# A change to a kernel

A Trainium2 kernel in raw Bass. Each change is traced through the code before it is run; then its result is given, and at the end why.

## The inputs

From the reference program:

~~~python
kernel_name = 'mk_decoder_postln_d1_seqx_r8_5469e0'
~~~

The reference program's inputs, by name, type and shape:

~~~text
x: float32 [16, 64, 512]
ctx_4096: float32 [16, 64, 512]
L0_attn_Wq: float32 [512, 512]
L0_attn_Wk: float32 [512, 128]
L0_attn_Wv: float32 [512, 128]
L0_attn_Wo: float32 [512, 512]
L0_xattn_Wq: float32 [512, 64]
L0_xattn_Wkv: float32 [1024, 64]
L0_xattn_Wout: float32 [64, 512]
L0_xattn_b_out: float32 [64]
L0_xattn_g: float32 [1, 64, 1]
L0_ffn_gate_w: float32 [16, 512]
L0_ffn_bias: float32 [16]
L0_ffn_Wg: float32 [16, 256, 512]
L0_ffn_Wu: float32 [16, 256, 512]
L0_ffn_Wd: float32 [16, 512, 256]
L0_ffn_Sg: float32 [256, 512]
L0_ffn_Su: float32 [256, 512]
L0_ffn_Sd: float32 [512, 256]
~~~

## The kernel

This version passes the check below. Parts that the changes do not touch are left out, as marked.

~~~python
from contextlib import ExitStack
import concourse.bass as bass
import concourse.mybir as mybir
import numpy as np
F32, F16, BF16, U32 = mybir.dt.float32, mybir.dt.float16, mybir.dt.bfloat16, mybir.dt.uint32
ALU = mybir.AluOpType
ACT = mybir.ActivationFunctionType
AX = mybir.AxisListType
B, S, H = 16, 64, 512
PAIRS = B // 2
HC = H // 128
NHQ, NHKV, D = 32, 8, 16
REP = NHQ // NHKV
NKV = NHKV * D
# ... lines 15 to 17 left out
WS = 64.0
NEG = -1e30
LANES, SUBS = 96, 2
# ... lines 21 to 28 left out
def due(count):
    return not isinstance(count, int) or count > 0
def decoder_layer(nc, d):
    ctx = ExitStack()
    with ctx:
        def sb(name, shape, dt=F32):
            return ctx.enter_context(nc.sbuf_tensor(name, shape, dt))
        pairs_stack = ExitStack()
        def sb_pairs(name, shape, dt=F32):
            return pairs_stack.enter_context(nc.sbuf_tensor(name, shape, dt))
        def sem(name):
            return ctx.enter_context(nc.semaphore(name))
        ident = sb("ident", [128, 128])
# ... lines 42 to 46 left out
        score = sb("score", [128, PAIRS, E])
# ... lines 48 to 54 stand in the diff
        wqkv_h = sb_pairs("wqkv_h", [128, HC, 768], F16)
        wqkv_l = sb_pairs("wqkv_l", [128, HC, 768], F16)
        wo = sb_pairs("wo", [128, REP, H])
# ... lines 58 to 72 left out
        x_st = sb_pairs("x_st", [128, H])
# ... lines 74 to 76 left out
        qk_cos = sb_pairs("qk_cos", [128, NHQ + NHKV, 2, 8])
# ... lines 78 to 88 stand in the diff
        st1 = sb_pairs("st1", [128, 6])
# ... lines 90 to 99 left out
        k_e = sb_pairs("k_e", [128, 2, H])
# ... lines 101 to 104 left out
        qsum = sb_pairs("qsum", [128, 8, XH])
# ... lines 106 to 113 stand in the diff
        oc = sb_pairs("oc", [128, H])
# ... lines 115 to 121 left out
        x2_st = sb_pairs("x2_st", [128, H])
# ... lines 123 to 142 stand in the diff
        s_kx, s_kxs, s_m, s_krec, s_mts = (sem(n) for n in ("s_kx", "s_kxs", "s_m", "s_krec", "s_mts"))
        s_qmm, s_qmax, s_qsub, s_qexp, s_qsum, s_qrec = (sem(n) for n in ("s_qmm", "s_qmax", "s_qsub", "s_qexp", "s_qsum", "s_qrec"))
        s_qnorm, s_qtr, s_xq = (sem(n) for n in ("s_qnorm", "s_qtr", "s_xq"))
        s_fin, s_oc, s_osq, s_var, s_vln, s_rst = (sem(n) for n in ("s_fin", "s_oc", "s_osq", "s_var", "s_vln", "s_rst"))
        s_ln2, s_rs2, s_x2st, s_x2t, s_xfh, s_xfl, s_gate, s_score = (
            sem(n) for n in ("s_ln2", "s_rs2", "s_x2st", "s_x2t", "s_xfh", "s_xfl", "s_gate", "s_score"))
        s_y2 = sem("s_y2")
        s_zero, s_ldsh, s_x2w = sem("s_zero"), sem("s_ldsh"), sem("s_x2w")
        s_out = [sem(f"s_out{i}") for i in range(4)]
# ... lines 152 to 158 stand in the diff
            iteration(1, True, True, True)
# ... lines 160 to 166 left out
        def q_runs(j, u, lag, keys, prev):
            return keys if u - 2 - lag >= 0 else prev
        def k_tile(j, u):
            return (j, u - 1) if u >= 1 else (j - 1, 7)
# ... lines 171 to 177 stand in the diff
            @block.sync
            def _(sp):
# ... lines 180 to 183 left out
                def load_x(j):
                    if due(4 * j - 3):
                        sp.wait_ge(s_ln1, 4 * j - 3)
                    sp.dma_start(x_st[:], d["x"][bass.ds(j, 1)].rearrange("o p h -> (o p) h")).then_inc(s_ld_x, 16)
# ... lines 188 to 232 left out
            def _(pe):
                def qkv(j):
                    pe.wait_ge(s_xh, j + 1)
                    pe.wait_ge(s_xl, j + 1)
                    if due(j):
                        pe.wait_ge(s_ot, j)
                    if due(4 * j - 3):
                        pe.wait_ge(s_ln1, 4 * j - 3)
                    parts = [(xt_h, wqkv_h), (xt_h, wqkv_l), (xt_l, wqkv_h)]
                    for lo, n in ((0, 512), (512, 256)):
                        for i, (x, w) in enumerate(parts):
                            for c in range(HC):
                                mm = pe.matmul(pa[:, lo:lo + n], x[:, c, :], w[:, c, lo:lo + n],
                                               start=(i == 0 and c == 0), stop=(i == 2 and c == HC - 1))
                    mm.then_inc(s_qkv, 1)
# ... lines 248 to 298 stand in the diff
                    pe.wait_ge(s_wraw, 16 * len(RAW))
                    for h in range(XH):
                        for b in range(2):
                            mm = pe.matmul(pf[64 * b:64 * b + 64, 64 * h:64 * h + 64], wv_in[:, h, :], wout_in[:, h, :],
                                           start=True, stop=True)
                    mm.then_inc(s_setp, 1)
                def attention(j):
                    pe.wait_ge(s_wl, 2)
                    qkv(j)
                    setup()
# ... lines 309 to 318 stand in the diff
                    pe.wait_ge(s_seta, SETA)
                def k_product(j, u):
# ... lines 321 to 324 left out
                        pe.wait_ge(s_kexp, 8 * j + u)
# ... lines 326 to 337 stand in the diff
                    pe.wait_ge(s_ld_ct, 16 * (j + 1))
# ... lines 339 to 352 left out
                def q_product(j, u):
# ... lines 354 to 357 left out
                        pe.wait_ge(s_qsub, 8 * j + u)
# ... lines 359 to 370 stand in the diff
                    pe.wait_ge(s_xq, 8 * j + 8)
                    for t in range(4):
                        for b in range(2):
                            mm = pe.matmul(pf[64 * b:64 * b + 64, :], m_t[:, t, b, :], x_q[:, b, t, :],
                                           start=(t == 0), stop=(t == 3))
                    mm.then_inc(s_fin, 1)
                def variance(j):
                    pe.wait_ge(s_osq, j + 1)
                    pe.matmul(pf[:], onesbd[:], osq[:], start=True, stop=True).then_inc(s_var, 1)
# ... lines 380 to 394 left out
                def iteration(j, attend, keys, prev):
                    for u in range(8):
# ... lines 397 to 409 stand in the diff
                            if u == 0:
                                k_contract(j - 1)
                            if u == 2:
                                k_matrix(j - 1)
                            if u == 4:
                                final(j - 1)
                        if attend:
                            if u == 1:
                                qkv(j + 1)
# ... lines 419 to 434 stand in the diff
                                turn_x2(j - 1)
                            if u == 7:
                                gate(j - 1)
                        if attend and u == 7:
# ... lines 439 to 441 left out
            def _(act):
                def split_x(j):
# ... lines 444 to 446 left out
                    act.activation(xt_h[:], xt_st[:], ACT.Copy).then_inc(s_xh, 1)
                def values(j):
                    act.wait_ge(s_rope, 4 * j + 3)
                    if due(j):
                        act.wait_ge(s_pv, j)
                    for b in range(2):
                        for g in range(2):
                            act.activation(vbd[64 * g:64 * g + 64, b, :, g, :],
                                           pa[64 * b:64 * b + 64, 640:768].rearrange("p (a g d) -> p a g d", a=4, g=2)[:, :, g, :],
# ... lines 456 to 483 stand in the diff
                    act.wait_ge(s_rs1, 2 * j + 1)
                    act.activation(rstd1[:], ln1[:], ACT.Exp, scale=-0.5).then_inc(s_rs1, 1)
                def split_c(j, b):
# ... lines 487 to 489 left out
                    act.activation(cs[64 * b:64 * b + 64, b, :], ctx_st[64 * b:64 * b + 64, :], ACT.Copy).then_inc(s_ch, 1)
                def split_x1(j, b):
                    act.wait_ge(s_ln1, 4 * j + 4)
# ... lines 493 to 507 left out
                def k_out(j, u):
                    b, dt = u // 4, u % 4
                    act.wait_ge(s_ktr, 8 * j + u + 1)
                    if u == 0:
# ... lines 512 to 518 stand in the diff
                        act.wait_ge(s_m, j)
                    act.activation(kx[:], pf[:], ACT.Copy).then_inc(s_kxs, 1)
                def q_exp(j, u):
                    act.wait_ge(s_qsub, 8 * j + u + 1)
                    act.activation(q_e[:, u % 2, :], q_e[:, u % 2, :], ACT.Exp, scale=1 / WS).then_inc(s_qexp, 1)
                def q_tout(j, u):
                    b, nt = u // 4, u % 4
                    act.wait_ge(s_qtr, 8 * j + u + 1)
                    if u == 0:
# ... lines 528 to 534 stand in the diff
                        act.wait_ge(s_ln2, 4 * j - 3)
                    act.activation(oc[:], pf[:], ACT.Identity, bias=bc[:]).then_inc(s_oc, 1)
                    act.wait_ge(s_oc, j + 1)
                    act.activation(osq[:], oc[:], ACT.Square).then_inc(s_osq, 1)
                def root_o(j):
                    act.wait_ge(s_var, j + 1)
                    act.activation(ort[:], pf[:], ACT.Ln, bias=eps[:]).then_inc(s_vln, 1)
                    act.wait_ge(s_vln, j + 1)
                    act.activation(ort[:], ort[:], ACT.Exp, scale=-0.5).then_inc(s_rst, 1)
# ... lines 544 to 551 left out
                def score_out(j):
                    act.wait_ge(s_gate, j + 1)
                    act.activation(score[:, bass.ds(j, 1), :].rearrange("p o e -> p (o e)"), pf[:, 0:E], ACT.Copy,
                                   scale=-1 / WS).then_inc(s_score, 1)
                def setup():
                    act.wait_ge(s_wraw, 16 * len(RAW))
                    act.activation(xwq_h[:], xw_in[:, 0, :], ACT.Copy, scale=WS).then_inc(s_seta, 1)
                    act.activation(xwk_h[:], xw_in[:, 1, :], ACT.Copy, scale=-1.0).then_inc(s_seta, 1)
                    act.activation(gw_h[:], gw_in[:], ACT.Copy, scale=WS).then_inc(s_seta, 1)
                def attention(j):
                    split_x(j)
                    setup()
# ... lines 564 to 574 stand in the diff
                    split_x1(j, 0)
                    split_x1(j, 1)
                    act.wait_ge(s_setv, SETV)
                def iteration(j, attend, keys, prev):
                    for u in range(8):
                        qj, qu = q_tile(j, u, 0)
# ... lines 581 to 588 stand in the diff
                            k_out(*k_tile(j, u))
                        if prev:
# ... lines 591 to 613 left out
                        if attend:
                            if u == 1:
# ... lines 616 to 630 stand in the diff
                    act.activation(wqkv_h[:, c:c + 2, :], w_in[:, c:c + 2, :], ACT.Copy, scale=WS).then_inc(s_wh, 1)
                walk(act, attention, iteration)
            @block.vector
            def _(dve):
                def rotate(j):
                    dve.wait_ge(s_qkv, j + 1)
                    if due(j):
                        dve.wait_ge(s_qkt, j)
                    qk = pa[:, 0:H + NKV].rearrange("p (a b c) -> p a b c", b=2, c=8)
                    n = NHQ + NHKV
                    dve.tensor_tensor(qk_cos[:].rearrange("p a b c -> p a (b c)"), qk.rearrange("p a b c -> p a (b c)"),
                                      rope[:, 0, :].unsqueeze(1).to_broadcast([128, n, 16]), ALU.mult).then_inc(s_rope, 1)
                    for half in range(2):
                        dve.tensor_tensor(qk_sin[:, :, half, :], qk[:, :, 1 - half, :],
                                          rope[:, 1, 8 * half:8 * half + 8].unsqueeze(1).to_broadcast([128, n, 8]),
                                          ALU.mult).then_inc(s_rope, 1)
                    dve.wait_ge(s_rope, 4 * j + 3)
# ... lines 648 to 678 stand in the diff
                    dve.memset(pause[:], 0.0)
                    dve.bn_aggr(mv1[:], st1[:]).then_inc(s_ln1, 1)
                def norm1(j):
                    dve.wait_ge(s_rs1, 2 * j + 2)
                    dve.tensor_scalar(xres[:, bass.ds(j, 1), :].rearrange("p o h -> p (o h)"), y1[:], mv1[:, 0:1], rstd1[:],
                                      ALU.subtract, ALU.mult).then_inc(s_ln1, 1)
                def k_max(j, u):
# ... lines 686 to 688 left out
                    dve.tensor_reduce(kmx[:, u:u + 1], pk[:, 0:512], AX.X, ALU.min).then_inc(s_kmax, 1)
# ... lines 690 to 740 left out
                def setup():
                    dve.wait_ge(s_const, 16 * len(CONSTS))
                    dve.tensor_copy(mask_q[:], mask_q_in).then_inc(s_setv, 1)
                    dve.tensor_copy(mask_k[:], mask_k_in).then_inc(s_setv, 1)
                    dve.wait_ge(s_wraw, 16 * len(RAW))
                    dve.tensor_reduce(bmean[:], xvec[:, 2:2 + XD], AX.X, ALU.add).then_inc(s_setv, 1)
                    dve.wait_ge(s_seta, SETA)
                    for raw, hi, lo in ((xw_in[:, 0, :], xwq_h[:], xwq_l[:]), (gw_in[:], gw_h[:], gw_l[:])):
                        dve.scalar_tensor_tensor(lo, raw, WS, hi, ALU.mult, ALU.subtract).then_inc(s_setv, 1)
                    dve.scalar_tensor_tensor(xwk_l[:], xw_in[:, 1, :], -1.0, xwk_h[:], ALU.mult, ALU.subtract).then_inc(s_setv, 1)
                def setup_values():
# ... lines 752 to 760 stand in the diff
                                          pmean[rows, :].unsqueeze(2).to_broadcast([64, XH, XD]), ALU.subtract).then_inc(s_setv, 1)
                def attention(j):
                    setup()
                    rotate(j)
# ... lines 765 to 774 stand in the diff
                    for u in range(8):
                        qj, qu = q_tile(j, u, 0)
                        tj, tu = q_tile(j, u, 1)
                        if u == 0 and prev:
# ... lines 779 to 796 left out
                        if attend:
                            if u == 1:
                                rotate(j + 1)
# ... lines 800 to 817 stand in the diff
                                             ALU.mult, ALU.subtract).then_inc(s_wl, 1)
# ... lines 819 to 828 stand in the diff
                    pool.tensor_tensor(q, q, qrec[:, u, :].unsqueeze(2).to_broadcast([128, XH, XD]),
                                       ALU.mult).then_inc(s_qnorm, 1)
# ... lines 831 to 840 left out
                def split_c(j, b):
# ... lines 842 to 844 left out
                    pool.tensor_tensor(cs[64 - 64 * b:128 - 64 * b, b, :], ctx_st[64 * b:64 * b + 64, :],
                                       cs[64 * b:64 * b + 64, b, :], ALU.subtract).then_inc(s_cl, 1)
                def split_x1(j, b):
# ... lines 848 to 850 left out
                    pool.tensor_tensor(xs[64 - 64 * b:128 - 64 * b, b, :],
                                       xres[64 * b:64 * b + 64, bass.ds(j, 1), :].rearrange("p o h -> p (o h)"),
# ... lines 853 to 861 stand in the diff
                    pool.wait_ge(s_cl, 2 * j + 2)
# ... lines 863 to 866 left out
                def iteration(j, attend, keys, prev):
                    for u in range(8):
                        tj, tu = q_tile(j, u, 1)
# ... lines 870 to 881 left out
                        if keys and prev:
# ... lines 883 to 886 left out
                                split_c(j, 1)
# ... lines 888 to 895 stand in the diff
                                split_c(j + 1, 0)
                        if prev and u == 7:
# ... lines 898 to 903 stand in the diff
        z = sb("z", [128, 2, I])
# ... lines 905 to 921 left out
        ones = sb("ones", [128, 128], F16)
        sel = sb("sel", [128, PAIRS, E], F16)
        mask = sb("mask", [128, PAIRS, TOPK, E])
        top = sb("top", [128, PAIRS, 8])
# ... lines 926 to 974 left out
        PIECES = [(0, GUC // 2), (GUC // 2, GUC)]
# ... lines 976 to 982 left out
        with nc.Block() as block:
# ... lines 984 to 1034 left out
            def _(pe):
                def shared(tiles):
                    first, behind = tiles[0], tiles[-1] + 1
# ... lines 1038 to 1146 left out
            def _(act):
# ... lines 1148 to 1152 left out
                def shared(tiles):
                    first, behind = tiles[0], tiles[-1] + 1
# ... lines 1155 to 1170 left out
                def split_gu(s, piece):
                    lo, hi = PIECES[piece]
# ... lines 1173 to 1252 left out
            def _(dve):
# ... lines 1254 to 1358 left out
                def split_gu(s, piece):
                    lo, hi = PIECES[piece]
                    dve.scalar_tensor_tensor(w_l[:, s, lo:hi], gu_raw[:, s, lo:hi], WS, w_h[:, s, lo:hi],
                                             ALU.mult, ALU.subtract).then_inc(s_gul, 1)
                def split_x(h, sub):
                    hi = xg_h[:, h, :, LANES * sub:LANES * sub + LANES]
# ... lines 1365 to 1457 left out
def layouts(i):
# ... lines 1459 to 1462 left out
    wo = i["L0_attn_Wo"].reshape(NHKV, REP, D, H).transpose(1, 0, 2, 3).reshape(REP, 128, H)
# ... lines 1464 to 1468 left out
    ang = (np.arange(S, dtype=np.float32)[:, None] * inv[None, :]).astype(np.float32)
    cos, sin = np.cos(ang) / np.float32(WS), np.sin(ang) / np.float32(WS)
    rope = np.stack([np.concatenate([cos, cos], 1), np.concatenate([-sin, sin], 1)], 1)
    q = np.arange(S)
# ... lines 1473 to 1478 stand in the diff
    gu, down = gu.reshape(E + 1, 128, -1), down.reshape(E + 1, 128, -1)
    return {
        "wgu": c(gu[1:].reshape(E * 128, -1)), "wdn": c(down[1:].reshape(E * 128, -1)), "wsh": c(np.concatenate([gu[0], down[0]], 1)),
        "tri": np.triu(np.ones((128, 128), np.float16), 1),
# ... lines 1483 to 1488 left out
        "xw": c(np.stack([dup(i["L0_xattn_Wq"].T), dup(xwkv[:H].T)], 1)),
        "wv": c(xwkv[H:].reshape(XH, XD, XD).transpose(1, 0, 2)),
        "wout": c(i["L0_xattn_Wout"].T.reshape(XH, XD, XD).transpose(1, 0, 2)),
        "xvec": c(np.concatenate([dup(b[:, None]), dup(g[:, None]), np.broadcast_to(b, (128, XD))], 1)),
# ... lines 1493 to 1499 stand in the diff
def kernel(**inputs):
# ... lines 1501 to 1509 left out
~~~

## The check

Each version is built for the chip and then run in the instruction-level simulator with its race detector on. The run must end, and the outputs must be finite and agree with the reference within bounds. A version can fail by a data race, a semaphore race, a deadlock, NaN or inf, wrong values, a read of memory that it has not written, or a refusal by the build. The simulator fills memory that was never written with NaN and refuses most reads of bytes that still belong to an earlier tile.

## Change 1, to the kernel above

~~~diff
--- before.py
+++ after.py
@@ -48,7 +48,11 @@
         sh_raw_t = sb("sh_raw", [128, WEXP])
         before = sb("before", [128, E, E])
         rope = sb_pairs("rope", [128, 2, 16])
-        kmask = sb_pairs("kmask", [128, NHKV])
+        kmask = sb_pairs("kmask", [128, 2])
+        ones_gd = sb_pairs("ones_gd", [128, 2 * D])
+        identb = sb_pairs("identb", [128, 128], BF16)
+        pick_g = sb_pairs("pick_g", [128, 4, 128], BF16)
+        bias_t = sb_pairs("bias_t", [128, 512], BF16)
         mask_q = sb_pairs("mask_q", [128, 128], BF16)
         mask_k = sb_pairs("mask_k", [128, NHKV, S], BF16)
         onesbd = sb_pairs("onesbd", [128, 128])
@@ -78,11 +82,10 @@
         qk_sin = sb_pairs("qk_sin", [128, NHQ + NHKV, 2, 8])
         vbd = sb_pairs("vbd", [128, 2, 4, 2, D])
         q_t = sb_pairs("q_t", [128, 2, REP, S])
-        kbd = sb_pairs("kbd", [128, 2, NHKV, S])
-        prob = sb_pairs("prob", [128, 2, 16, S])
-        amax = sb_pairs("amax", [128, 2, 16])
-        asum = sb_pairs("asum", [128, 2, 16])
-        arec = sb_pairs("arec", [128, 2, 16])
+        kbd = sb_pairs("kbd", [128, 2, 2, S])
+        amax = sb_pairs("amax", [128, 2, 4, 4])
+        shift = sb_pairs("shift", [128, 2, 128, 2], BF16)
+        arec = sb_pairs("arec", [128, 512])
         prob_t = sb_pairs("prob_t", [128, 2, 4, 256])
         o_t = sb_pairs("o_t", [128, REP, 2, S])
         y1 = sb_pairs("y1", [128, H])
@@ -106,8 +109,9 @@
         qrec = sb_pairs("qrec", [128, 8, XH])
         q_e = sb_pairs("q_e", [128, 2, H])
         x_q = sb_pairs("x_q", [128, 2, 4, H])
-        mask_q_in = prob[:].rearrange("p b g m -> p (b g m)")[:, 0:128]
-        mask_k_in = prob[:, 1, 0:NHKV, :]
+        staged = prob_t[:].rearrange("p b g c -> p (b g c)")
+        mask_q_in, mask_k_in = staged[:, 0:128], staged[:, 128:640].rearrange("p (g m) -> p g m", m=S)
+        pick_in, bias_in = staged[:, 640:1152].rearrange("p (g m) -> p g m", m=128), staged[:, 1152:1664]
         zero = sb_pairs("zero", [128, H])
         w_in = k_t[:].rearrange("p b t c -> p (b t c)")[:, 0:HC * 768].rearrange("p (c n) -> p c n", c=HC)
         xw_in = x_q[:].rearrange("p b t c -> p (b t c)")[:, 0:2 * H].rearrange("p (c n) -> p c n", c=2)
@@ -123,20 +127,18 @@
         sh_raw = sh_raw_t[:]
         x2_rows = nc.dram_tensor("x2_rows", (B * S, H), F32, kind="Internal").ap()
         y_rows = nc.dram_tensor("y_rows", (TILES * LANES, H), F32, kind="Internal").ap()
-        pa = ctx.enter_context(nc.psum_tensor("pa", [128, 1536], F32))
-        pf = ctx.enter_context(nc.psum_tensor("pf", [128, 512], F32))
-        pk = ctx.enter_context(nc.psum_tensor("pk", [128, 1024], F32))
-        px = ctx.enter_context(nc.psum_tensor("px", [128, 1024], F32))
-        pgu = pk[:].rearrange("p (i c) -> p i c", i=2)
-        py = px[:].rearrange("p (i c) -> p i c", i=2)
-        pzt = pf[:, 0:256]
+        pa = pairs_stack.enter_context(nc.psum_tensor("pa", [128, 2048], F32))
+        pf = pairs_stack.enter_context(nc.psum_tensor("pf", [128, 512], F32))
+        pk = pairs_stack.enter_context(nc.psum_tensor("pk", [128, 512], F32))
+        px = pairs_stack.enter_context(nc.psum_tensor("px", [128, 512], F32))
+        pt = pairs_stack.enter_context(nc.psum_tensor("pt", [128, 512], F32))
         s_const, s_wraw, s_wqkv, s_wh, s_wl = (sem(n) for n in ("s_const", "s_wraw", "s_wqkv", "s_wh", "s_wl"))
-        s_setv, s_setp, s_seta = sem("s_setv"), sem("s_setp"), sem("s_seta")
+        s_setv, s_setp, s_seta, s_setg = sem("s_setv"), sem("s_setp"), sem("s_seta"), sem("s_setg")
         s_ld_xt, s_ld_x, s_ld_c, s_ld_ct = (sem(n) for n in ("s_ld_xt", "s_ld_x", "s_ld_c", "s_ld_ct"))
         s_xh, s_xl, s_qkv, s_rope, s_vbd = (sem(n) for n in ("s_xh", "s_xl", "s_qkv", "s_rope", "s_vbd"))
         s_qkt, s_qts, s_kbd, s_sc = (sem(n) for n in ("s_qkt", "s_qts", "s_kbd", "s_sc"))
-        s_amax, s_asub, s_aexp, s_asum, s_arec = (sem(n) for n in ("s_amax", "s_asub", "s_aexp", "s_asum", "s_arec"))
-        s_anorm, s_pt, s_pts, s_pv, s_ot, s_wo = (sem(n) for n in ("s_anorm", "s_pt", "s_pts", "s_pv", "s_ot", "s_wo"))
+        s_amax, s_shift, s_sht, s_bias, s_sct, s_aexp = (sem(n) for n in ("s_amax", "s_shift", "s_sht", "s_bias", "s_sct", "s_aexp"))
+        s_pv, s_aln, s_arec, s_ot, s_wo = (sem(n) for n in ("s_pv", "s_aln", "s_arec", "s_ot", "s_wo"))
         s_ln1, s_rs1 = sem("s_ln1"), sem("s_rs1")
         s_ch, s_cl, s_x1h, s_x1l = (sem(n) for n in ("s_ch", "s_cl", "s_x1h", "s_x1l"))
         s_kmm, s_kmax, s_kexp, s_ktr, s_kts = (sem(n) for n in ("s_kmm", "s_kmax", "s_kexp", "s_ktr", "s_kts"))
@@ -152,7 +154,7 @@
         s_route, s_gu, s_sg, s_z, s_zh, s_zl, s_y, s_acc = (
             sem(n) for n in ("s_route", "s_gu", "s_sg", "s_z", "s_zh", "s_zl", "s_y", "s_acc"))
         s_stat3, s_rs3, s_norm3 = sem("s_stat3"), sem("s_rs3"), sem("s_norm3")
-        SETA, SETV, SETM = 3, 15, 10
+        SETA, SETV, SETM, SETG = 3, 16, 11, 3
         def walk(eng, attention, iteration):
             attention(0)
             iteration(0, True, True, False)
@@ -171,7 +173,7 @@
         def k_runs(u, keys, prev):
             return keys if u >= 1 else prev
         CONSTS = [("ident", ident), ("rope", rope), ("kmask", kmask), ("mask_q", mask_q_in), ("mask_k", mask_k_in),
-                  ("onesbd", onesbd)]
+                  ("onesbd", onesbd), ("ones_gd", ones_gd), ("pick_g", pick_in), ("bias_t", bias_in)]
         RAW = [("wo", wo), ("xw", xw_in), ("wv", wv_in), ("wout", wout_in), ("xvec", xvec),
                ("gw", gw_in), ("gbias", gbias), ("before", before)]
         with nc.Block() as block:
@@ -248,51 +250,57 @@
                 def turn_qk(j):
                     pe.wait_ge(s_rope, 4 * j + 4)
                     for r in range(REP):
-                        pe.transpose(pa[:, 1024 + 128 * r:1152 + 128 * r],
+                        pe.transpose(pa[:, 1536 + 128 * r:1664 + 128 * r],
                                      qk_cos[:, :, :, :].rearrange("p a b c -> p (a b c)")[:, 128 * r:128 * r + 128], ident[:])
+                    pe.transpose(pa[:, 1024:1152],
+                                 qk_cos[:, :, :, :].rearrange("p a b c -> p (a b c)")[:, H:H + NKV], ident[:]).then_inc(s_qkt, 1)
+                def scores(j):
+                    pe.wait_ge(s_qts, j + 1)
+                    pe.wait_ge(s_kbd, j + 1)
                     pe.wait_ge(s_vbd, 4 * j + 4)
-                    pe.transpose(pa[:, 768:896],
-                                 qk_cos[:, :, :, :].rearrange("p a b c -> p (a b c)")[:, H:H + NKV], ident[:]).then_inc(s_qkt, 1)
-                def scores(j, b):
-                    if b == 0:
-                        pe.wait_ge(s_qts, j + 1)
-                        pe.wait_ge(s_kbd, j + 1)
-                    else:
-                        pe.wait_ge(s_asub, 2 * j + 1)
-                    for rp in range(2):
-                        out = pa[:, 512 * rp:512 * rp + 512]
-                        pe.matmul(out, mask_q[:], mask_k[:].rearrange("p g m -> p (g m)"), start=True, stop=False)
-                        mm = pe.matmul(out, q_t[:, b, 2 * rp:2 * rp + 2, :].rearrange("p r q -> p (r q)"),
-                                       kbd[:, b].rearrange("p g m -> p (g m)"), start=False, stop=True)
+                    for g in range(4):
+                        pe.matmul(pa[:, 512 * g:512 * g + 512], mask_q[:], mask_k[:].rearrange("p g m -> p (g m)"),
+                                  start=True, stop=False)
+                    for b in range(2):
+                        for rp in range(2):
+                            for g in range(4):
+                                lo, rows = 512 * g + 256 * b, slice(32 * g, 32 * g + 32)
+                                out = pa[:, lo:lo + 256].rearrange("p (i r m) -> p r i m", i=2, r=2)[:, rp]
+                                mm = pe.matmul(out, q_t[rows, b, 2 * rp:2 * rp + 2, :].rearrange("p r q -> p (r q)"),
+                                               kbd[rows, b].rearrange("p i m -> p (i m)"), start=False, stop=(b == 1 and rp == 1))
                     mm.then_inc(s_sc, 1)
-                PT_BANK = [1024, 0, 512, 1024]
-                def turn_prob(j, t):
-                    b, half = t // 2, t % 2
-                    pe.wait_ge(s_anorm, 2 * j + b + 1)
-                    if t == 1:
-                        pe.wait_ge(s_asub, 2 * j + 2)
-                    if t == 3:
-                        pe.wait_ge(s_pts, 4 * j + 1)
-                    for g in range(2):
-                        gp = 2 * half + g
+                def turn_shift(j):
+                    pe.wait_ge(s_shift, 2 * j + 2)
+                    for b in range(2):
                         for rp in range(2):
-                            lo = PT_BANK[t] + 256 * g + 128 * rp
-                            mm = pe.transpose(pa[:, lo:lo + 128],
-                                              prob[:, b, 8 * rp + 2 * gp:8 * rp + 2 * gp + 2, :].rearrange("p g m -> p (g m)"),
-                                              ident[:])
-                    mm.then_inc(s_pt, 1)
+                            lo = 256 * b + 128 * rp
+                            mm = pe.matmul(pa[:, lo:lo + 128], shift[:, b, :, rp], identb[:], start=True, stop=True)
+                    mm.then_inc(s_sht, 1)
+                def scores_t(j):
+                    pe.wait_ge(s_bias, j + 1)
+                    for g in range(4):
+                        pe.matmul(pa[:, 512 * g:512 * g + 512], pick_g[:, g, :], bias_t[:], start=True, stop=False)
+                    for b in range(2):
+                        for g in range(4):
+                            lo, rows = 512 * g + 256 * b, slice(32 * g, 32 * g + 32)
+                            mm = pe.matmul(pa[:, lo:lo + 256], kbd[rows, b].rearrange("p i m -> p (i m)"),
+                                           q_t[rows, b].rearrange("p r q -> p (r q)"), start=False, stop=(b == 1))
+                    mm.then_inc(s_sct, 1)
                 def weigh_values(j):
+                    pe.wait_ge(s_aexp, 2 * j + 2)
                     for b in range(2):
-                        pe.wait_ge(s_pts, 4 * j + 2 * b + 2)
                         for gp in range(4):
-                            mm = pe.matmul(pa[32 * gp:32 * gp + 32, 256 * b:256 * b + 256],
-                                           vbd[:, b, gp].rearrange("p g d -> p (g d)"), prob_t[:, b, gp, :],
+                            pe.matmul(pa[32 * gp:32 * gp + 32, 256 * b:256 * b + 256],
+                                      vbd[:, b, gp].rearrange("p g d -> p (g d)"), prob_t[:, b, gp, :], start=True, stop=True)
+                    for b in range(2):
+                        for gp in range(4):
+                            mm = pe.matmul(pa[32 * gp:32 * gp + 32, 512 + 256 * b:768 + 256 * b], ones_gd[:], prob_t[:, b, gp, :],
                                            start=True, stop=True)
                     mm.then_inc(s_pv, 1)
                 def out_proj(j):
                     pe.wait_ge(s_ot, j + 1)
                     for r in range(REP):
-                        mm = pe.matmul(pa[:, 512:1024], o_t[:, r].rearrange("p b q -> p (b q)"), wo[:, r, :],
+                        mm = pe.matmul(pa[:, 1024:1536], o_t[:, r].rearrange("p b q -> p (b q)"), wo[:, r, :],
                                        start=(r == 0), stop=(r == REP - 1))
                     mm.then_inc(s_wo, 1)
                 def setup():
@@ -309,10 +317,10 @@
                     pe.wait_ge(s_const, 16 * len(CONSTS))
                     turn_qk(j)
                     pe.wait_ge(s_setv, SETM)
-                    scores(j, 0)
-                    scores(j, 1)
-                    for t in range(4):
-                        turn_prob(j, t)
+                    scores(j)
+                    pe.wait_ge(s_setg, SETG)
+                    turn_shift(j)
+                    scores_t(j)
                     weigh_values(j)
                     out_proj(j)
                     pe.wait_ge(s_setv, SETV)
@@ -326,12 +334,12 @@
                     pe.matmul(pk[:, 0:512], xwk_h[:, 128 * dt:128 * dt + 128], cs[:, b, :], start=True, stop=False)
                     pe.matmul(pk[:, 0:512], xwk_l[:, 128 * dt:128 * dt + 128], cs[:, b, :], start=False,
                               stop=True).then_inc(s_kmm, 1)
-                def k_turn(j, u):
+                def k_turn(j, u, behind):
                     pe.wait_ge(s_kexp, 8 * j + u + 1)
-                    if due(8 * j + u):
-                        pe.wait_ge(s_kts, 8 * j + u)
+                    if due(behind):
+                        pe.wait_ge(s_xq, behind)
                     for t in range(4):
-                        mm = pe.transpose(pk[:, 512 + 128 * t:640 + 128 * t], k_e[:, u % 2, 128 * t:128 * t + 128], ident[:])
+                        mm = pe.transpose(pt[:, 128 * t:128 * t + 128], k_e[:, u % 2, 128 * t:128 * t + 128], ident[:])
                     mm.then_inc(s_ktr, 1)
                 def k_contract(j):
                     pe.wait_ge(s_kts, 8 * j + 8)
@@ -359,12 +367,12 @@
                     pe.matmul(px[:, 0:512], xs[:, b, 128 * nt:128 * nt + 128], xwq_h[:], start=True, stop=False)
                     pe.matmul(px[:, 0:512], xs[:, b, 128 * nt:128 * nt + 128], xwq_l[:], start=False,
                               stop=True).then_inc(s_qmm, 1)
-                def q_turn(j, u):
+                def q_turn(j, u, behind):
                     pe.wait_ge(s_qnorm, 8 * j + u + 1)
-                    if due(8 * j + u):
-                        pe.wait_ge(s_xq, 8 * j + u)
+                    if due(behind):
+                        pe.wait_ge(s_kts, behind)
                     for t in range(4):
-                        mm = pe.transpose(px[:, 512 + 128 * t:640 + 128 * t], q_e[:, u % 2, 128 * t:128 * t + 128], ident[:])
+                        mm = pe.transpose(pt[:, 128 * t:128 * t + 128], q_e[:, u % 2, 128 * t:128 * t + 128], ident[:])
                     mm.then_inc(s_qtr, 1)
                 def final(j):
                     pe.wait_ge(s_mts, j + 1)
@@ -397,13 +405,15 @@
                         qj, qu = q_tile(j, u, 0)
                         tj, tu = q_tile(j, u, 2)
                         if q_runs(j, u, 2, keys, prev):
-                            q_turn(tj, tu)
+                            q_turn(tj, tu, 8 * j + u - 1)
                         if keys:
                             k_product(j, u)
-                        if k_runs(u, keys, prev):
-                            k_turn(*k_tile(j, u))
+                        if attend and u == 5:
+                            scores_t(j + 1)
                         if q_runs(j, u, 0, keys, prev):
                             q_product(qj, qu)
+                        if k_runs(u, keys, prev):
+                            k_turn(*k_tile(j, u), 8 * j + u - 3)
                         if prev and u == 5:
                             variance(j - 1)
                         if prev:
@@ -419,16 +429,10 @@
                             if u == 2:
                                 turn_qk(j + 1)
                             if u == 3:
-                                scores(j + 1, 0)
+                                scores(j + 1)
                             if u == 4:
-                                scores(j + 1, 1)
-                            if u == 5:
-                                turn_prob(j + 1, 0)
-                                turn_prob(j + 1, 1)
+                                turn_shift(j + 1)
                             if u == 6:
-                                turn_prob(j + 1, 2)
-                                turn_prob(j + 1, 3)
-                            if u == 7:
                                 weigh_values(j + 1)
                         if prev:
                             if u == 6:
@@ -456,28 +460,26 @@
                                            ACT.Copy, scale=1 / WS).then_inc(s_vbd, 1)
                 def q_out(j):
                     act.wait_ge(s_qkt, j + 1)
-                    if due(2 * j):
-                        act.wait_ge(s_sc, 2 * j)
+                    if due(j):
+                        act.wait_ge(s_sct, j)
                     act.activation(q_t[:].rearrange("p b r q -> p r b q"),
-                                   pa[:, 1024:1536].rearrange("p (r b q) -> p r b q", r=REP, b=2), ACT.Copy).then_inc(s_qts, 1)
+                                   pa[:, 1536:2048].rearrange("p (r b q) -> p r b q", r=REP, b=2), ACT.Copy).then_inc(s_qts, 1)
+                def shift_out(j):
+                    act.wait_ge(s_sht, j + 1)
+                    act.activation(bias_t[64:128, :], pa[64:128, 0:512], ACT.Copy).then_inc(s_bias, 1)
                 def a_exp(j, b):
-                    act.wait_ge(s_asub, 2 * j + b + 1)
-                    act.activation(prob[:, b], prob[:, b], ACT.Exp, scale=D ** -0.5).then_inc(s_aexp, 1)
-                PT_BANK = [1024, 0, 512, 1024]
-                def prob_out(j, t):
-                    b, half = t // 2, t % 2
-                    act.wait_ge(s_pt, 4 * j + t + 1)
-                    if t == 0:
-                        if due(j):
-                            act.wait_ge(s_pv, j)
-                    act.activation(prob_t[:, b, 2 * half:2 * half + 2, :].rearrange("p g c -> p (g c)"),
-                                   pa[:, PT_BANK[t]:PT_BANK[t] + 512], ACT.Copy).then_inc(s_pts, 1)
-                def o_out(j):
+                    act.wait_ge(s_sct, j + 1)
+                    if due(j):
+                        act.wait_ge(s_pv, j)
+                    act.activation(prob_t[:, b], pa[:].rearrange("p (g b c) -> p g b c", g=4, b=2)[:, :, b, :],
+                                   ACT.Exp, scale=D ** -0.5).then_inc(s_aexp, 1)
+                def a_total(j):
                     act.wait_ge(s_pv, j + 1)
                     if due(j):
-                        act.wait_ge(s_wo, j)
-                    act.activation(o_t[:].rearrange("p r b q -> p b r q"),
-                                   pa[:, 0:512].rearrange("p (b r q) -> p b r q", r=REP, b=2), ACT.Copy).then_inc(s_ot, 1)
+                        act.wait_ge(s_ot, j)
+                    act.activation(arec[:], pa[:, 512:1024], ACT.Ln).then_inc(s_aln, 1)
+                    act.wait_ge(s_aln, j + 1)
+                    act.activation(arec[:], arec[:], ACT.Exp, scale=-1.0).then_inc(s_arec, 1)
                 def root1(j):
                     act.wait_ge(s_ln1, 4 * j + 3)
                     act.activation(ln1[:], mv1[:, 1:2], ACT.Ln, bias=eps[:]).then_inc(s_rs1, 1)
@@ -512,7 +514,7 @@
                         if due(j):
                             act.wait_ge(s_kx, j)
                     act.activation(k_t[:, b, :, 128 * dt:128 * dt + 128],
-                                   pk[:, 512:1024].rearrange("p (t c) -> p t c", t=4), ACT.Copy).then_inc(s_kts, 1)
+                                   pt[:].rearrange("p (t c) -> p t c", t=4), ACT.Copy).then_inc(s_kts, 1)
                 def kx_out(j):
                     act.wait_ge(s_kx, j + 1)
                     if due(j):
@@ -528,7 +530,7 @@
                         if due(j):
                             act.wait_ge(s_fin, j)
                     act.activation(x_q[:, b, :, 128 * nt:128 * nt + 128],
-                                   px[:, 512:1024].rearrange("p (t c) -> p t c", t=4), ACT.Copy).then_inc(s_xq, 1)
+                                   pt[:].rearrange("p (t c) -> p t c", t=4), ACT.Copy).then_inc(s_xq, 1)
                 def centre(j):
                     act.wait_ge(s_fin, j + 1)
                     if due(4 * j - 3):
@@ -564,11 +566,11 @@
                     act.wait_ge(s_setv, SETM)
                     values(j)
                     q_out(j)
+                    shift_out(j)
+                    act.wait_ge(s_setg, SETG)
                     a_exp(j, 0)
                     a_exp(j, 1)
-                    for t in range(4):
-                        prob_out(j, t)
-                    o_out(j)
+                    a_total(j)
                     split_c(j, 0)
                     split_c(j, 1)
                     root1(j)
@@ -581,8 +583,8 @@
                         tj, tu = q_tile(j, u, 2)
                         if attend and u == 0:
                             split_x(j + 1)
-                        if attend and u == 7:
-                            o_out(j + 1)
+                        if attend and u == 5:
+                            shift_out(j + 1)
                         if q_runs(j, u, 2, keys, prev):
                             q_tout(tj, tu)
                         if k_runs(u, keys, prev):
@@ -616,15 +618,12 @@
                                 values(j + 1)
                             if u == 2:
                                 q_out(j + 1)
-                            if u in (3, 4):
-                                a_exp(j + 1, u - 3)
                             if u == 5:
-                                prob_out(j + 1, 0)
-                                prob_out(j + 1, 1)
+                                a_exp(j + 1, 0)
+                                a_exp(j + 1, 1)
                             if u == 6:
                                 split_c(j + 1, 0)
-                                prob_out(j + 1, 2)
-                                prob_out(j + 1, 3)
+                                a_total(j + 1)
                 act.preload_act_table_set("natural_log_exp_and_others")
                 act.wait_ge(s_wqkv, 16)
                 for c in range(0, HC, 2):
@@ -648,31 +647,36 @@
                     dve.tensor_tensor(qk_cos[:], qk_cos[:], qk_sin[:], ALU.add).then_inc(s_rope, 1)
                 def key_blocks(j):
                     dve.wait_ge(s_qkt, j + 1)
-                    if due(2 * j):
-                        dve.wait_ge(s_sc, 2 * j)
+                    if due(j):
+                        dve.wait_ge(s_sct, j)
                     dve.tensor_tensor(kbd[:],
-                                      pa[:, 768:896].rearrange("p (b m) -> p b m", b=2).unsqueeze(2).to_broadcast([128, 2, NHKV, S]),
-                                      kmask[:].unsqueeze(1).unsqueeze(3).to_broadcast([128, 2, NHKV, S]), ALU.mult).then_inc(s_kbd, 1)
-                def a_softmax(j, b):
-                    sc = pa[:, 0:1024].rearrange("p (g m) -> p g m", m=S)
-                    dve.wait_ge(s_sc, 2 * j + b + 1)
-                    dve.tensor_reduce(amax[:, b, :], sc, AX.X, ALU.max).then_inc(s_amax, 1)
-                    dve.wait_ge(s_amax, 2 * j + b + 1)
-                    if due(4 * j - 2 + 2 * b):
-                        dve.wait_ge(s_pt, 4 * j - 2 + 2 * b)
-                    dve.tensor_tensor(prob[:, b], sc, amax[:, b, :].unsqueeze(2).to_broadcast([128, 16, S]),
-                                      ALU.subtract).then_inc(s_asub, 1)
-                def a_total(j, b):
-                    dve.wait_ge(s_aexp, 2 * j + b + 1)
-                    dve.tensor_reduce(asum[:, b, :], prob[:, b], AX.X, ALU.add).then_inc(s_asum, 1)
-                    dve.wait_ge(s_asum, 2 * j + b + 1)
-                    if due(2 * j - 1 + b):
-                        dve.wait_ge(s_anorm, 2 * j - 1 + b)
-                    dve.reciprocal(arec[:, b, :], asum[:, b, :]).then_inc(s_arec, 1)
+                                      pa[:, 1024:1152].rearrange("p (b m) -> p b m", b=2).unsqueeze(2).to_broadcast([128, 2, 2, S]),
+                                      kmask[:].unsqueeze(1).unsqueeze(3).to_broadcast([128, 2, 2, S]), ALU.mult).then_inc(s_kbd, 1)
+                def a_max(j):
+                    sc = pa[:].rearrange("p (g b x m) -> p g b x m", g=4, b=2, m=S)
+                    dve.wait_ge(s_sc, j + 1)
+                    if due(j):
+                        dve.wait_ge(s_sht, j)
+                    for b in range(2):
+                        dve.tensor_reduce(amax[:, b], sc[:, :, b], AX.X, ALU.max).then_inc(s_amax, 1)
+                    top = amax[:].rearrange("p b g x -> p b (g x)")
+                    hi = shift[:, :, 64:72, :].rearrange("p b c r -> p b (c r)")
+                    lo = shift[:, :, 96:104, :].rearrange("p b c r -> p b (c r)")
+                    dve.wait_ge(s_amax, 2 * j + 2)
+                    dve.tensor_scalar(hi, top, -1.0, None, ALU.mult).then_inc(s_shift, 1)
+                    dve.wait_ge(s_shift, 2 * j + 1)
+                    dve.scalar_tensor_tensor(lo, top, -1.0, hi, ALU.mult, ALU.subtract).then_inc(s_shift, 1)
+                def o_norm(j):
+                    dve.wait_ge(s_arec, j + 1)
+                    if due(j):
+                        dve.wait_ge(s_wo, j)
+                    dve.tensor_tensor(o_t[:].rearrange("p r b q -> p b r q"),
+                                      pa[:, 0:512].rearrange("p (b r q) -> p b r q", r=REP, b=2),
+                                      arec[:].rearrange("p (b r q) -> p b r q", r=REP, b=2), ALU.mult).then_inc(s_ot, 1)
                 def norm1_stats(j):
                     dve.wait_ge(s_wo, j + 1)
                     dve.wait_ge(s_ld_x, 16 * (j + 1))
-                    dve.tensor_tensor(y1[:], pa[:, 512:1024], x_st[:], ALU.add).then_inc(s_ln1, 1)
+                    dve.tensor_tensor(y1[:], pa[:, 1024:1536], x_st[:], ALU.add).then_inc(s_ln1, 1)
                     dve.wait_ge(s_ln1, 4 * j + 1)
                     dve.bn_stats(st1[:], y1[:]).then_inc(s_ln1, 1)
                     dve.wait_ge(s_ln1, 4 * j + 2)
@@ -752,9 +756,9 @@
                     dve.wait_ge(s_setp, 1)
                     dve.tensor_reduce(pmean[:], pf[:].rearrange("p (h o) -> p h o", o=XD), AX.X, ALU.add).then_inc(s_setv, 1)
                     dve.scalar_tensor_tensor(bc[:], bmean[:], -1 / XD, xvec[:, 0:1], ALU.mult, ALU.add).then_inc(s_setv, 1)
-                    dve.wait_ge(s_setv, 11)
+                    dve.wait_ge(s_setv, 12)
                     dve.tensor_scalar(pmean[:], pmean[:], 1 / XD, None, ALU.mult).then_inc(s_setv, 1)
-                    dve.wait_ge(s_setv, 13)
+                    dve.wait_ge(s_setv, 14)
                     for b in range(2):
                         rows = slice(64 * b, 64 * b + 64)
                         dve.tensor_tensor(pbd[rows, :, b, :], pf[rows, :].rearrange("p (h o) -> p h o", o=XD),
@@ -765,10 +769,8 @@
                     key_blocks(j)
                     setup_values()
                     dve.wait_ge(s_setv, SETM)
-                    for b in range(2):
-                        a_softmax(j, b)
-                    for b in range(2):
-                        a_total(j, b)
+                    a_max(j)
+                    o_norm(j)
                     norm1_stats(j)
                     norm1(j)
                 def iteration(j, attend, keys, prev):
@@ -800,18 +802,16 @@
                             if u == 2:
                                 key_blocks(j + 1)
                             if u == 3:
-                                a_softmax(j + 1, 0)
-                            if u == 4:
-                                a_total(j + 1, 0)
-                                a_softmax(j + 1, 1)
-                            if u == 5:
-                                a_total(j + 1, 1)
+                                a_max(j + 1)
+                            if u == 7:
+                                o_norm(j + 1)
                         if prev and u == 5:
                             norm2_stats(j - 1)
                 dve.memset(vbd[:], 0.0).then_inc(s_setv, 1)
                 dve.memset(zero[:], 0.0).then_inc(s_setv, 1)
                 dve.memset(pbd[:], 0.0).then_inc(s_setv, 1)
                 dve.memset(eps[:], EPS).then_inc(s_setv, 1)
+                dve.memset(shift[:], 0.0).then_inc(s_setv, 1)
                 for c in range(0, HC, 2):
                     dve.wait_ge(s_wh, c // 2 + 1)
                     dve.scalar_tensor_tensor(wqkv_l[:, c:c + 2, :], w_in[:, c:c + 2, :], WS, wqkv_h[:, c:c + 2, :],
@@ -819,10 +819,11 @@
                 walk(dve, attention, iteration)
             @block.gpsimd
             def _(pool):
-                def a_norm(j, b):
-                    pool.wait_ge(s_arec, 2 * j + b + 1)
-                    pool.tensor_tensor(prob[:, b], prob[:, b], arec[:, b, :].unsqueeze(2).to_broadcast([128, 16, S]),
-                                       ALU.mult).then_inc(s_anorm, 1)
+                def setup():
+                    pool.wait_ge(s_const, 16 * len(CONSTS))
+                    pool.tensor_copy(identb[:], ident[:]).then_inc(s_setg, 1)
+                    pool.tensor_copy(pick_g[:], pick_in).then_inc(s_setg, 1)
+                    pool.tensor_copy(bias_t[0:64, :], bias_in[0:64, :]).then_inc(s_setg, 1)
                 def q_norm(j, u):
                     pool.wait_ge(s_qrec, 8 * j + u + 1)
                     q = q_e[:, u % 2, :].rearrange("p (h d) -> p h d", d=XD)
@@ -853,9 +854,7 @@
                                        xs[64 * b:64 * b + 64, b, :], ALU.subtract).then_inc(s_x1l, 1)
                 def attention(j):
                     split_x(j)
-                    a_norm(j, 0)
-                    a_norm(j, 1)
-                    pool.wait_ge(s_anorm, 2 * j + 2)
+                    setup()
                     split_c(j, 0)
                     pool.wait_ge(s_cl, 2 * j + 1)
                     split_c(j, 1)
@@ -888,8 +887,6 @@
                             if u in (1, 2):
                                 split_x1(j, u - 1)
                         if attend:
-                            if u in (4, 5):
-                                a_norm(j + 1, u - 4)
                             if u == 6:
                                 if due(8 * j + u - 2):
                                     pool.wait_ge(s_qnorm, 8 * j + u - 2)
@@ -898,6 +895,13 @@
                             keep_x2(j - 1)
                 walk(pool, attention, iteration)
         pairs_stack.close()
+        pa = ctx.enter_context(nc.psum_tensor("pa_r", [128, 1536], F32))
+        pf = ctx.enter_context(nc.psum_tensor("pf_r", [128, 512], F32))
+        pk = ctx.enter_context(nc.psum_tensor("pk_r", [128, 1024], F32))
+        px = ctx.enter_context(nc.psum_tensor("px_r", [128, 1024], F32))
+        pgu = pk[:].rearrange("p (i c) -> p i c", i=2)
+        py = px[:].rearrange("p (i c) -> p i c", i=2)
+        pzt = pf[:, 0:256]
         w_h = sb("w_h", [128, 2, WEXP], F16)
         w_l = sb("w_l", [128, 2, WEXP], F16)
         sg = sb("sg", [128, 2, I])
@@ -1473,6 +1477,14 @@
     mask_k = np.where(q[None, :] > q[:, None], np.float32(NEG), np.float32(0))[:, None, :].repeat(NHKV, 1)
     mask_q = np.tile(np.eye(S, dtype=np.float32), (1, 2))
     mask_q, mask_k = (np.concatenate([m, np.zeros_like(m)], 0) for m in (mask_q, mask_k))
+    pick_g = np.zeros((128, 4, 2, S), np.float32)
+    for gp in range(4):
+        for half in range(2):
+            pick_g[0:S, gp, half] = np.eye(S)
+            pick_g[[64 + 2 * gp + half, 96 + 2 * gp + half], gp, half] = 1
+    pick_g = pick_g.reshape(128, 4, 128)
+    bias_t = np.where(q[:, None] > q[None, :], np.float32(NEG), np.float32(0))[:, None, :].repeat(2 * REP, 1).reshape(S, 512)
+    bias_t = np.concatenate([bias_t, np.zeros_like(bias_t)], 0)
     wg, wu, wd = (np.concatenate([i["L0_ffn_S" + n][None], i["L0_ffn_W" + n]], 0) for n in "gud")
     gu = np.stack([wg, wu], 1).transpose(0, 3, 1, 2).reshape(E + 1, HC, 128, 2 * I).transpose(0, 2, 1, 3)
     down = wd.transpose(0, 2, 1).reshape(E + 1, I // 128, 128, H).transpose(0, 2, 1, 3)
@@ -1493,7 +1505,9 @@
         "gw": c(i["L0_ffn_gate_w"].T.reshape(HC, 128, E).transpose(1, 0, 2)),
         "gbias": c(np.broadcast_to(i["L0_ffn_bias"], (128, E))),
         "ident": np.eye(128, dtype=np.float32), "rope": c(dup(rope)),
-        "kmask": c(np.repeat(np.eye(NHKV, dtype=np.float32), D, 0)),
+        "kmask": c(np.tile(np.repeat(np.eye(2, dtype=np.float32), D, 0), (4, 1))),
+        "ones_gd": c(np.kron(np.eye(2, dtype=np.float32), np.ones((S, D), np.float32))),
+        "pick_g": c(pick_g), "bias_t": c(bias_t),
         "mask_q": c(mask_q), "mask_k": c(mask_k),
         "onesbd": c(np.kron(np.eye(2, dtype=np.float32), np.full((S, S), 1 / S, np.float32))),
     }
~~~

### Trace

1. Hunks in order.
 - Buffers: `kmask` becomes [128,2]; `ones_gd`, `identb`, `pick_g`, `bias_t` and `shift` are new; `kbd` shrinks; `prob` and `asum` go; `arec` becomes [128,512].
 - Staging of constants moves from `prob` to `prob_t`, columns 0 to 1663.
 - PSUM: `pa` has four banks; `pf`, `pk`, `px` and the new `pt` have one each; the second phase makes its own set after `pairs_stack.close()`.
 - Semaphores: `s_shift`, `s_sht`, `s_bias`, `s_sct`, `s_aln`, `s_setg` arrive; SETV is 16, SETM 11, SETG 3.
 - PE: `turn_qk`, `scores`, `turn_shift`, `scores_t`, `weigh_values`, `out_proj` on new banks; `k_turn` and `q_turn` share `pt` and take `behind`.
 - Act: `shift_out`, `a_exp`, `a_total`, and `pt` readers. DVE: `key_blocks`, `a_max`, `o_norm`, one more memset. Pool: `setup`, no `a_norm`.
 - Host: `pick_g`, `bias_t`, `ones_gd`, tiled `kmask`.

2. PSUM space. The first set is 4+1+1+1+1 = 8 banks, and the second is 3+1+2+2 = 8. The Trainium skill's page on PSUM gives 8 banks per partition, so both fit, one after the other.

3. `s_setv` counts. The DVE does five memsets (vbd, zero, pbd, eps, shift), then mask_q 6, mask_k 7, bmean 8, and three splits to 11. That is SETM. Then pmean 12, bc 13, scaled pmean 14, two pbd 16 = SETV. The waits on 12 and 14 match pmean and its scaling.

4. Does `a_exp(0)` overwrite staged constants still being read? Act waits `s_setv` SETM (mask copies done) and `s_setg` SETG (Pool copies done) before the first `a_exp`. The largest staged column is 1663, below 2048. `shift_out(0)` writes `bias_t[64:128]` and Pool writes `bias_t[0:64]`, which are disjoint. `scores_t` follows both `s_setg` and `s_bias`.

5. Values of the transposed scores.
 - In `scores`, bank g holds (b, i, r, m). `sc` reads it as (g b x m) with x = 2i + rp, so `amax` has index 4g + 2i + rp.
 - `hi` flattens (c r) with c = 64 + 2g + i, giving 2(2g+i) + rp, which is the same index.
 - `turn_shift` puts row c at column 256b + 128rp + 64r' + q, which is (b, r, q) with r = 2rp + r'.
 - `pick_g` selects rows 64+2g+half and 96+2g+half plus the causal identity. The causal rows have NEG where m > q.
 - The remaining shift rows are zero from the memset.
 - `ones_gd` sums over m within each half, and `arec` is exp(-ln(sum)) with a sum near 1 or more.
 The algebra agrees.

6. `pa` banks, steady trip. `qkv` writes banks 0 and 1 after `s_ot` j, which follows `a_total` and `o_norm`, and after `s_ln1` 4j-3, the read of bank 2. `turn_qk` writes banks 3 and 2. `scores` waits `s_qts` (bank 3), `s_kbd` (bank 2), `s_vbd` (bank 1), and `s_rope` was waited earlier (banks 0 and 1). `turn_shift` waits `s_shift` 2j+2, which follows both reductions. `scores_t` waits `s_bias`, after the read of bank 0. `weigh_values` waits `s_aexp` 2j+2. `out_proj` waits `s_ot`. No overlap appears. The K=32 row tiles g write only bank g, so two row tiles never share a bank, as the PSUM page asks.

7. Act, slot 5: `shift_out(j+1)` needs `turn_shift` from PE slot 4, and `a_exp` needs `scores_t` in PE slot 5, which needs only that `shift_out`. No cycle. Slot 6: `a_total` needs `weigh_values` in PE slot 6. Slot 7: `o_norm` follows. No stall shows in the printed lines.

8. Shared `pt`. Write n = 8j+u. The PE in slot n issues `q_turn` of tile n-4 (lag 2, as `q_runs` uses u-2-lag) and then `k_turn` of tile n-1 (`k_tile`). The body of `q_tile` is left out; its index follows from `q_runs`.
 - `q_turn` overwrites k tile n-2, so it needs `s_kts` >= n-1. Its argument is `8 * j + u - 1`, which is exact.
 - `k_turn` overwrites q tile n-4, so it needs `s_xq` >= n-3. Its argument is `8 * j + u - 3`, also exact.

9. First trips. In j=0 no `q_turn` runs before u=4. At u=2, `k_turn` of tile 1 has `behind` = -1, so it has no `s_xq` wait, and the old `s_kts` wait is gone. Does it overwrite tile 0 while `k_out` reads it? `k_turn` waits `s_kexp` 2. On Act, `k_out(*k_tile(j, u))` for tile 0 stands in slot 1, and no printed line of the slot before it exponentiates a k tile. The k exponential of tile 1 therefore stands in the left-out lines after it. The PSUM page calls the ScalarE queue strict FIFO, so `s_kexp` 2 appears to come after that read. The exact placement is unseen.

10. Middle trip: j=3, u=2, n=26. `q_turn` of tile 22 waits `s_kts` 25; k tile 24 was turned in slot 25 and its `k_out` makes the count 25. Met.

11. Last trip. The argument grows with the slot, but k tiles end. There are PAIRS = 8 pairs and 8 k tiles each. `k_out` increments `s_kts` by 1 per tile, and `k_contract(j)` waits `8 * j + 8`, so the final count is 64. The call of the tail iteration is left out, but `final(j - 1)` and `gate(j - 1)` for pair 7 need j=8 with `prev` true. There is no pair 8, so `keys` is false there, which is the case `q_runs` and `k_runs` distinguish.

12. Tail slots at j=8:
 - u=0: `q_turn` of tile 60 waits `s_kts` 63, met. `k_turn` of tile 63 waits `s_xq` 61, met.
 - u=1: `q_turn` of tile 61 waits 64, met once tile 63 is copied out.
 - u=2: `q_runs(8, 2, 2, False, True)` has u-4 < 0, so it returns `prev` and the turn runs. `behind` = 64+2-1 = 65, `due(65)` holds, and `pe.wait_ge(s_kts, 65)` is issued.
 Can anything raise `s_kts` to 65? `k_runs(2, False, True)` returns `keys`, which is false, so Act has no further `k_out`. The only printed increment of `s_kts` is in `k_out`. The wait can never be met.

13. Consequence: PE stops before `q_turn` of tile 62. Act then waits in `q_tout` for `s_qtr` 63, `s_xq` stays at 62, and `final(7)`, which wants `s_xq` 64, is never reached. The version before waited `s_xq` 8j+u of the tile itself, at most 63 here, so that bound was safe.

14. Weighing. The attention rewrite, counts and banks close. The point in step 9 rests on unseen placement but probably closes. The tail wait on 65 against a maximum of 64 is certain on every schedule, so the forecast is a hang in the tail iteration.

Verdict before the run: it deadlocks (chance of passing: 4 in 100).

### Result

The version deadlocked.

~~~text
DeadlockException: Deadlock detected!
simulate(): machine quiescent with 18 timeline(s) still parked — deadlock:
  Core 0: PE waits for ACT, ACT waits for PE.
  The program has branches, so an instruction said to be still to come may never run.
  Core 0: PE is stuck at I-660 (Matmult, kernel.py:342): s_xq (Sem157) is 8 and must be >= 9. ACT I-1686 (Activation, kernel.py:532) would add 1, but ACT is stuck at it; 23 more ins
~~~

## Trying a fix

PE waits at line 342, the transpose in `k_turn`, for `s_xq` 9 at count 8: `8 * j + u - 3` is 9 at j=1, u=4. ACT, at line 532 in `q_tout`, would supply it, but tile 8 first waits `s_fin` 1. `final(0)` stands after that `k_turn`; the new wait closes the cycle. (Message cut after "23 more ins".) Final must precede the turn; moving `k_turn` down would put it behind `k_contract`, which needs it. Step 12's later wait for `s_kts` 65 needs a cap at 64. Without alternation in `pt`, each turn also needs its own earlier tile's copy: tail `q_turn` slots 2 and 3, first-trip `k_turn` slots 2 and 3. Restoring both dropped waits supplies that.

~~~diff
--- before.py
+++ after.py
@@ -337,4 +337,6 @@
                 def k_turn(j, u, behind):
                     pe.wait_ge(s_kexp, 8 * j + u + 1)
+                    if due(8 * j + u):
+                        pe.wait_ge(s_kts, 8 * j + u)
                     if due(behind):
                         pe.wait_ge(s_xq, behind)
@@ -370,4 +372,6 @@
                 def q_turn(j, u, behind):
                     pe.wait_ge(s_qnorm, 8 * j + u + 1)
+                    if due(8 * j + u):
+                        pe.wait_ge(s_xq, 8 * j + u)
                     if due(behind):
                         pe.wait_ge(s_kts, behind)
@@ -406,5 +410,5 @@
                         tj, tu = q_tile(j, u, 2)
                         if q_runs(j, u, 2, keys, prev):
-                            q_turn(tj, tu, 8 * j + u - 1)
+                            q_turn(tj, tu, 8 * j + (u - 1 if keys else min(u - 1, 0)))
                         if keys:
                             k_product(j, u)
@@ -413,4 +417,6 @@
                         if q_runs(j, u, 0, keys, prev):
                             q_product(qj, qu)
+                        if prev and u == 4:
+                            final(j - 1)
                         if k_runs(u, keys, prev):
                             k_turn(*k_tile(j, u), 8 * j + u - 3)
@@ -422,6 +428,4 @@
                             if u == 2:
                                 k_matrix(j - 1)
-                            if u == 4:
-                                final(j - 1)
                         if attend:
                             if u == 1:
~~~

`final(0)` needs `s_xq` 8, which is present, and `s_mts` 1, so it can release tile 8 before `k_turn` asks for 9. In the tail the `s_kts` waits are 63, 64, 64, 64, all reachable, and `s_xq` 62 and 63 guard the last two turns. The restored counts were already met in the passing version. The main risk is a left-out consumer order or a race in the attention rewrite that the early stop hid. Chance of passing: 84 in 100.

The patched version passed the check.

The run confirms the repair as a whole, not each hunk, and the version was not run on a chip. Issuing `final(j - 1)` before `k_turn` cures the cycle, and the cap makes every tail wait reachable. The restored waits repeat bounds already held in the middle trips, so they count only at the ends; no run tested them alone. The slot 4 `k_turn` can no longer go ahead of `final`'s waits.

## Why change 1 failed

A wait must not precede, on its own queue, the work its increment needs; the rule comes from the code. Before the change `k_turn` waited only on its own pipeline's counts, `s_kexp` and `s_kts`, since k and q tiles had separate banks, so `final` could stand behind it. A chip would hang too (not run): the Trainium skill's page on debugging hangs names unsatisfiable semaphore waits as a cause.

The trace in hindsight. The trace reached the outcome by a wrong cause. Step 12 decided it: the tail wait `pe.wait_ge(s_kts, 65)` against a maximum of 64. That fault is real in the code but was never reached; the patched version removes it with `8 * j + (u - 1 if keys else min(u - 1, 0))`.

Step 13, "PE stops before `q_turn` of tile 62" and "`s_xq` stays at 62", and step 14, "a hang in the tail iteration", name the wrong place: the run never gets to the tail.

Step 8 counted `behind` correctly for trips in which k and q turns alternate, but calls it exact without the tail, where `q_turn` of tiles 62 and 63 follows another q tile and needs `s_xq`. Step 10 ran only `q_turn` in a middle slot and never set `k_turn` against `final`. Step 9 rested on left-out lines; the patched version adds an `s_kts` wait there, and the result does not settle whether it was needed.

To carry over. When two pipelines are made to share one buffer and each writer waits for the other's copy-out, follow all the waits that stand before that copy-out, those met only at the first tile of a pair included; where they lead back to the writer's own queue, check that their producer is issued before the new wait; then check the counts in the tail, and what guards two turns of one pipeline in a row.
